# A change to a kernel

A Trainium2 kernel in raw Bass. Each change is traced through the code before it is run; then its result is given, and at the end why.

## The inputs

From the reference program:

~~~python
kernel_name = 'mk_adj_preln_d2_adj_r2_13f6dd'
~~~

The reference program's inputs, by name, type and shape:

~~~text
x: float32 [2048, 512]
adj: float32 [2048, 2048]
L0_gnn_adj_scaling_factor: float32 []
L0_gnn_weight: float32 [512, 512]
L0_gnn_wgt_alpha: float32 []
L0_gnn_act_alpha: float32 []
L0_gnn_act_alpha2: float32 []
~~~

## The kernel

This version passes the check below.

~~~python
import numpy as np
import concourse.bass as bass
from concourse import mybir
from contextlib import ExitStack
P = 128
N = 2048
D = 512
T = N // P
KD = D // P
W = N // 2
B = W // P
UNITS = 2 * T
PAIR = 2 * N
ACT_LEVELS = 2 ** 4 - 1
WGT_LEVELS = 2 ** 3 - 1
SA = 256.0
SG = 256.0
SZ = 32.0
GROUPS = (0, 2, 6, 10, T)
MAGIC = 1.5 * 2.0 ** 23
EPS = 1e-5
ACT_COPIES = 4
SPILL = 7
def gnn_kernel(nc, x, adj, adj_scale, weight, wgt_alpha, act_alpha, act_alpha2, out):
    f32, f16 = mybir.dt.float32, mybir.dt.float16
    ALU, ACT = mybir.AluOpType, mybir.ActivationFunctionType
    ds = bass.ds
    ctx = ExitStack()
    with ctx:
        def sb(name, cols, dt=f32):
            return ctx.enter_context(nc.sbuf_tensor(name, [P, cols], dt))
        def pb(name, cols, dt=f32):
            return ctx.enter_context(nc.psum_tensor(name, [P, cols], dt))
        def sem(name):
            return ctx.enter_context(nc.semaphore(name))
        z_dram = nc.dram_tensor("z_spill", [T - SPILL, P, 2 * D], f16, kind="Internal").ap()
        at = sb("at", T * PAIR, f16)
        feat = sb("feat", T * D)
        featp = feat[:, :].bitcast(f16)
        small = sb("small", T * D, f16)
        a_in = sb("a_in", 4 * W)
        split = sb("split", 2 * 2 * W, f16)
        tmp = sb("tmp", 2 * D)
        tmpp = tmp[:, :].bitcast(f16)
        ident = sb("ident", P, f16)
        mean_of = sb("mean_of", P)
        scal = sb("scal", 4)
        rec = sb("rec", 4)
        cst = sb("cst", 8)
        c_act, c_sup, c_out, c_wgt = cst[:, 0:1], cst[:, 1:2], cst[:, 2:3], cst[:, 3:4]
        pos_magic, b_wgt = cst[:, 4:5], cst[:, 5:6]
        st = sb("st", 8 * 6)
        mv = sb("mv", T * 2)
        mv3 = mv[:, :].rearrange("p (t two) -> p t two", two=2)
        agg = sb("agg", 2)
        pause = sb("pause", 1)
        mean = sb("mean", T)
        var = sb("var", 2 * T)
        inv = sb("inv", 2 * T)
        nt1 = sb("nt1", 2 * T)
        nt2 = sb("nt2", 2 * T)
        rowsum = sb("rowsum", UNITS)
        mask = sb("mask", T)
        rd = sb("rd", T)
        shift = sb("shift", T)
        cz = sb("cz", T)
        wstat = sb("wstat", 4)
        def late(tile, off, cols, dt):
            v = at[:, tile * PAIR + off:tile * PAIR + off + cols * (2 if dt == f32 else 1)]
            return v.bitcast(f32) if dt == f32 else v
        acc = late(15, 0, N, f32)
        w_raw = late(14, 0, KD * D, f32)
        w_int = late(13, 0, KD * D, f16)
        hq = [late(13, 2048 + 1024 * k, 2 * D, f16) for k in range(2)]
        xq = [late(12, 2048 * k, 2 * D, f32) for k in range(2)]
        sq = [late(11, 2048 * k, 2 * D, f32) for k in range(2)]
        hT = [late(10, 1024 * k, 2 * D, f16) for k in range(2)]
        ps_t = [pb(f"ps_t{k}", W, f16) for k in range(2)]
        ps_u = pb("ps_u", 2 * D)
        ps_uh = ps_u[:, :].bitcast(f16)
        ps_p = pb("ps_p", 2 * D)
        ps_m = pb("ps_m", D)
        def t_bank(q, part):
            return ps_t[part][:, :] if q % 2 == 0 else ps_uh[:, part * W:(part + 1) * W]
        def sup_banks(m):
            return ps_u if m % 2 == 0 else ps_p
        scal_in = sem("scal_in")
        w_in = [sem("w_in0"), sem("w_in1")]
        x_in = [sem(f"x_in{n}") for n in range(T // 2)]
        a_arr = [sem(f"a_arr{k}") for k in range(4)]
        x1_stored = sem("x1_stored")
        z_stored = [sem("z_stored0"), sem("z_stored1")]
        z_back = [sem(f"z_back{k}") for k in range(T - SPILL)]
        x1_back = [sem("x1_back0"), sem("x1_back1")]
        out_stored = [sem("out_stored0"), sem("out_stored1")]
        consts = sem("consts")
        chain = sem("chain")
        cst_ready = sem("cst_ready")
        var_ready = sem("var_ready")
        sd_ready = sem("sd_ready")
        wst_ready = sem("wst_ready")
        wst_ps = sem("wst_ps")
        w_scaled = sem("w_scaled")
        w_ready = sem("w_ready")
        c_wgt_ready = sem("c_wgt_ready")
        shift_ready = sem("shift_ready")
        xn_ready = sem("xn_ready")
        xq_ready = sem("xq_ready")
        hq_ready = sem("hq_ready")
        hT_ps = sem("hT_ps")
        hT_ready = sem("hT_ready")
        hT_moved = sem("hT_moved")
        sup_ps = sem("sup_ps")
        sup_out = sem("sup_out")
        sup_clamped = sem("sup_clamped")
        sq_ready = sem("sq_ready")
        hi_ready = sem("hi_ready")
        lo_ready = sem("lo_ready")
        thi_ps = sem("thi_ps")
        tlo_ps = sem("tlo_ps")
        athi = sem("athi")
        atlo = sem("atlo")
        acc_done = sem("acc_done")
        col_ps = sem("col_ps")
        prod_done = sem("prod_done")
        prod_free = sem("prod_free")
        gt_ready = sem("gt_ready")
        ghi = sem("ghi")
        g_ready = sem("g_ready")
        sum_ready = sem("sum_ready")
        shi = sem("shi")
        slo = sem("slo")
        half_used = sem("half_used")
        zhi = sem("zhi")
        y_done = sem("y_done")
        block = ctx.enter_context(nc.Block())
        adj_cols = adj.rearrange("(j p) c -> p j c", p=P)
        x_tiles = x.rearrange("(t p) d -> p t d", p=P)
        out_tiles = out.rearrange("(t p) d -> p t d", p=P)
        feat3 = feat[:, :].rearrange("p (t d) -> p t d", d=D)
        def unit_in(k):
            return a_in[:, k * W:(k + 1) * W]
        def part(k, lo):
            return split[:, (2 * k + lo) * W:(2 * k + lo + 1) * W]
        def at_half(r, lo, h):
            return at[:, ds(r * PAIR + lo * N + h * W, W)]
        def at_block(r, lo, j):
            return at[:, ds(r * PAIR + lo * N + j * P, P)]
        def g_part(t, lo):
            return featp[:, ds(t * 2 * D + lo * D, D)]
        def z_part(j, lo):
            if j < SPILL:
                return small[:, (2 * j + lo) * D:(2 * j + lo + 1) * D]
            return g_part(j - SPILL, lo)
        @block.sync
        def _(sp):
            def load_x(n):
                sp.dma_start(feat3[:, 2 * n:2 * n + 2, :], x_tiles[:, 2 * n:2 * n + 2, :]).then_inc(x_in[n], 16)
            for h in range(2):
                sp.dma_start(w_raw[:, 2 * h * D:2 * (h + 1) * D].rearrange("p (k d) -> p k d", d=D),
                             weight.rearrange("(k p) d -> p k d", p=P)[:, 2 * h:2 * h + 2, :]).then_inc(w_in[h], 16)
            load_x(0)
            load_x(1)
            for n, v in enumerate((adj_scale, wgt_alpha, act_alpha, act_alpha2)):
                sp.dma_start(scal[:, n:n + 1], v.partition_broadcast(P)).then_inc(scal_in, 16)
            for n in range(2, T // 2):
                load_x(n)
            def rows(lot, k):
                sp.dma_start(unit_in(k), adj[ds((2 * lot + k // 2) * P, P), (k % 2) * W:(k % 2 + 1) * W])\
                  .then_inc(a_arr[k], 16)
            for k in range(4):
                rows(0, k)
            with sp.Fori(1, UNITS // 4) as lot:
                for k in range(4):
                    sp.wait_ge(hi_ready, 4 * lot + k - 3)
                    sp.wait_ge(lo_ready, 4 * lot + k - 3)
                    sp.wait_ge(acc_done, 4 * lot + k - 3)
                    rows(lot, k)
            def store_x1(n, t, k):
                sp.wait_ge(prod_free, 2 + t + k)
                if not (isinstance(n, int) and n == 0):
                    sp.wait_ge(x1_stored, 16 * n)
                sp.dma_start(out_tiles[:, ds(t, k), :], feat3[:, ds(t, k), :]).then_inc(x1_stored, 16)
            store_x1(0, 0, 4)
            store_x1(1, 4, 4)
            def columns(lot, k):
                sp.dma_start(unit_in(k).rearrange("p (j c) -> p j c", c=P),
                             adj_cols[:, (k % 2) * B:(k % 2 + 1) * B, ds((2 * lot + k // 2) * P, P)])\
                  .then_inc(a_arr[k], 16)
            for k in range(4):
                sp.wait_ge(hi_ready, UNITS - 3 + k)
                sp.wait_ge(lo_ready, UNITS - 3 + k)
                sp.wait_ge(acc_done, UNITS - 3 + k)
                columns(0, k)
            with sp.Fori(0, 4) as k:
                store_x1(k + 2, 2 * k + 8, 2)
            def spill(m, n):
                sp.wait_ge(prod_free, 18 + m + 1)
                sp.dma_start(z_dram[ds(m - SPILL, 1), :, :].rearrange("a p d -> p (a d)"),
                             tmpp[:, n * 2 * D:(n + 1) * 2 * D]).then_inc(z_stored[n], 16)
            def sum_lot(c, last, spills):
                for k in range(4):
                    if not last:
                        sp.wait_ge(slo, 4 * c + k + 1)
                        columns(c + 1, k)
                    if spills and k == 1:
                        spill(2 * c - 1, 1)
                if spills:
                    spill(2 * c, 0)
            with sp.Fori(0, 4) as c:
                sum_lot(c, False, False)
            with sp.Fori(4, 7) as c:
                sum_lot(c, False, True)
            sum_lot(7, True, True)
            spill(T - 1, 1)
            for k in range(T - SPILL):
                m = SPILL + k
                sp.wait_ge(half_used, UNITS - 1 if k < B else UNITS)
                sp.wait_ge(z_stored[m % 2], 16 * ((m - SPILL) // 2 + 1))
                sp.dma_start(featp[:, k * 2 * D:(k + 1) * 2 * D], z_dram[k]).then_inc(z_back[k], 16)
            def load_x1(t, n):
                sp.dma_start(a_in[:, n * D:(n + 1) * D], out[ds(t * P, P), :]).then_inc(x1_back[n], 16)
            def store_out(t, n):
                sp.wait_ge(prod_free, 34 + t + 1)
                sp.dma_start(out[ds(t * P, P), :], a_in[:, (2 + n) * D:(3 + n) * D]).then_inc(out_stored[n], 16)
            sp.wait_ge(slo, UNITS)
            sp.wait_ge(x1_stored, 16 * 6)
            for n in range(2):
                load_x1(n, n)
            with sp.Fori(0, T // 2 - 1) as c:
                for n in range(2):
                    store_out(2 * c + n, n)
                    load_x1(2 * c + n + 2, n)
            for n in range(2):
                store_out(T - 2 + n, n)
            for n in range(2):
                sp.wait_ge(out_stored[n], 16 * (T // 2))
        @block.gpsimd
        def _(pool):
            nc.gpsimd.memset(mean_of[:, :], 1.0 / P).then_inc(consts, 1)
            nc.gpsimd.memset(ident[:, :], 0.0).then_inc(consts, 1)
            pool.wait_ge(consts, 2)
            nc.gpsimd.affine_select(out=ident[:, :], in_=ident[:, :], compare_op=ALU.not_equal, fill=1.0,
                                    base=0, pattern=[[-1, P]], channel_multiplier=1).then_inc(consts, 1)
            def accumulate(lot, k, first):
                half = acc[:, (k % 2) * W:(k % 2 + 1) * W]
                pool.wait_ge(a_arr[k], 16 * (lot + 1))
                if first and k < 2:
                    nc.gpsimd.tensor_scalar(half, unit_in(k), 0.0, 1.0, ALU.add, ALU.mult).then_inc(acc_done, 1)
                else:
                    pool.wait_ge(acc_done, 4 * lot + k - 1)
                    nc.gpsimd.tensor_tensor(half, half, unit_in(k), ALU.add).then_inc(acc_done, 1)
            def rows_out(n):
                pool.wait_ge(xq_ready, n + 1)
                if n >= 2:
                    pool.wait_ge(hT_ps, n - 1)
                nc.gpsimd.tensor_scalar(hq[n % 2], xq[n % 2], -MAGIC, 1.0, ALU.add, ALU.mult).then_inc(hq_ready, 1)
            def support_out(m):
                pool.wait_ge(sup_clamped, m + 1)
                nc.gpsimd.tensor_scalar(small[:, 2 * m * D:2 * (m + 1) * D], sq[m % 2], -MAGIC, 1.0,
                                        ALU.add, ALU.mult).then_inc(sq_ready, 1)
            for n in range(T // 2):
                rows_out(n)
                if n >= 3:
                    support_out(n - 3)
            for k in range(2):
                accumulate(0, k, True)
            for m in range(T // 2 - 3, T // 2):
                support_out(m)
            for k in (2, 3):
                accumulate(0, k, True)
            with pool.Fori(1, UNITS // 4) as lot:
                for k in range(4):
                    accumulate(lot, k, False)
        @block.scalar
        def _(act):
            def root(n, a, b):
                act.wait_ge(var_ready, n)
                nc.scalar.activation(nt1[:, a:b] if isinstance(a, int) else nt1[:, ds(a, b)],
                                     var[:, a:b] if isinstance(a, int) else var[:, ds(a, b)],
                                     ACT.Sqrt).then_inc(sd_ready, 1)
            def hi_rows(u, q, lot):
                act.wait_ge(a_arr[q % 4], 16 * (lot + 1))
                if not (isinstance(u, int) and u < 2):
                    act.wait_ge(thi_ps, u - 1)
                    act.wait_ge(lo_ready, u - 1)
                nc.scalar.activation(part(q % 2, 0), unit_in(q % 4), ACT.Copy, scale=SA,
                                     accum_out=rowsum[:, ds(u, 1)]).then_inc(hi_ready, 1)
            def hi_columns(u, r, q):
                act.wait_ge(thi_ps, u + 1)
                nc.scalar.activation(at_half(r, 0, q % 2), t_bank(q, 0), ACT.Copy).then_inc(athi, 1)
            def normalise(n):
                if 2 * n in GROUPS:
                    act.wait_ge(shift_ready, GROUPS.index(2 * n) + 1)
                if n >= 2:
                    act.wait_ge(hq_ready, n - 1)
                for t in (2 * n, 2 * n + 1):
                    last = nc.scalar.activation(xq[n % 2][:, (t % 2) * D:(t % 2 + 1) * D], feat[:, t * D:(t + 1) * D],
                                                ACT.Relu, bias=shift[:, t:t + 1], scale=rd[:, t:t + 1])
                last.then_inc(xn_ready, 1)
            def copy_transposes(m):
                act.wait_ge(hT_ps, m + 1)
                if m >= 2:
                    act.wait_ge(sup_ps, m - 1)
                nc.scalar.activation(hT[m % 2], ps_t[m % 2][:, :], ACT.Copy).then_inc(hT_ready, 1)
            def scale_support(m):
                act.wait_ge(sup_ps, m + 1)
                if m >= 2:
                    act.wait_ge(sq_ready, m - 1)
                nc.scalar.activation(sq[m % 2], sup_banks(m)[:, :], ACT.Identity,
                                     bias=pos_magic, scale=c_sup).then_inc(sup_out, 1)
            def group_root(g):
                root(g + 1, GROUPS[g] + (g > 0), GROUPS[g + 1] + 1)
            group_root(0)
            normalise(0)
            act.wait_ge(c_wgt_ready, 1)
            for h in range(2):
                half = w_raw[:, 2 * h * D:2 * (h + 1) * D]
                nc.scalar.activation(half, half, ACT.Identity, bias=b_wgt, scale=c_wgt).then_inc(w_scaled, 1)
                if h == 0:
                    group_root(1)
            normalise(1)
            copy_transposes(0)
            normalise(2)
            scale_support(0)
            copy_transposes(1)
            group_root(2)
            for n in range(3, T // 2):
                if n <= ACT_COPIES:
                    scale_support(n - 2)
                normalise(n)
                if n <= ACT_COPIES:
                    copy_transposes(n - 1)
                else:
                    scale_support(n - 2)
                if n == 4:
                    group_root(3)
            hi_rows(0, 0, 0)
            hi_rows(1, 1, 0)
            scale_support(T // 2 - 2)
            hi_columns(0, 0, 0)
            scale_support(T // 2 - 1)
            with act.Fori(0, (UNITS - 4) // 4) as b:
                for q in range(4):
                    u = 4 * b + q + 2
                    hi_rows(u, q + 2, b + (q + 2) // 4)
                    hi_columns(u - 1, 2 * b + (q + 1) // 2, q + 1)
            for u in (UNITS - 2, UNITS - 1):
                hi_rows(u, u % 4, u // 4)
                if u == UNITS - 1:
                    act.wait_ge(col_ps, 1)
                hi_columns(u - 1, (u - 1) // 2, u - 1)
            hi_columns(UNITS - 1, T - 1, 1)
            root(5, 0, T + 8)
            def g_hi(first, stored, tiles):
                act.wait_ge(x1_stored, stored)
                for n in range(tiles):
                    act.wait_ge(gt_ready, first + n + 1)
                    nc.scalar.activation(g_part(first + n, 0), tmp[:, (n % 2) * D:(n % 2 + 1) * D],
                                         ACT.Relu).then_inc(ghi, 1)
            def sum_hi(c, k):
                v = 4 * c + k
                act.wait_ge(sum_ready, v + 1)
                if not (isinstance(c, int) and v < 2):
                    act.wait_ge(half_used, v - 1)
                nc.scalar.activation(part(k % 2, 0), unit_in(k), ACT.Copy).then_inc(shi, 1)
            g_hi(0, 16, 4)
            root(6, T + 8, T + 10)
            sum_hi(0, 0)
            sum_hi(0, 1)
            with act.Fori(1, 3) as k:
                g_hi(4 * k, 32 * k, 4)
                root(6 + k, 2 * k + T + 8, 2)
            g_hi(12, 80, 2)
            root(9, T + 14, T + 16)
            g_hi(14, 96, 2)
            def z_hi(m, k, spilled):
                act.wait_ge(half_used, 2 * m + 2)
                if spilled == 2:
                    act.wait_ge(z_stored[k], 8 * (m - SPILL - 1 + k))
                dst = tmpp[:, k * 2 * D:k * 2 * D + D] if spilled else small[:, ds(m * 2 * D, D)]
                nc.scalar.activation(dst, ps_p[:, k * D:(k + 1) * D], ACT.Copy,
                                     scale=cz[:, ds(m, 1)]).then_inc(zhi, 1)
            def act_sums(c, first, spilled):
                if not first:
                    sum_hi(c, 0)
                    sum_hi(c, 1)
                    z_hi(2 * c - 1, 1, spilled)
                sum_hi(c, 2)
                sum_hi(c, 3)
                z_hi(2 * c, 0, spilled)
            act_sums(0, True, 0)
            with act.Fori(1, 4) as c:
                act_sums(c, False, 0)
            act_sums(4, False, 1)
            with act.Fori(5, T // 2) as c:
                act_sums(c, False, 2)
            z_hi(T - 1, 1, 2)
        @block.vector
        def _(dve):
            count = [0]
            def link_at(base, ins, fill=None):
                ins.then_inc(chain, 1)
                if fill:
                    fill()
                dve.wait_ge(chain, base + 1)
                return base + 1
            def link(ins, fill=None):
                count[0] = link_at(count[0], ins, fill)
            def newton(n, a, w, base, fill=()):
                fill = list(fill) + [None] * (5 - len(fill))
                s = (lambda t: t[:, ds(a, w)])
                dve.wait_ge(sd_ready, n)
                base = link_at(base, nc.vector.reciprocal(s(inv), s(nt1)), fill[0])
                base = link_at(base, nc.vector.tensor_tensor(s(nt2), s(inv), s(inv), ALU.mult), fill[1])
                base = link_at(base, nc.vector.tensor_tensor(s(nt2), s(nt2), s(var), ALU.mult), fill[2])
                base = link_at(base, nc.vector.tensor_scalar(s(nt2), s(nt2), -0.5, 1.5, ALU.mult, ALU.add), fill[3])
                return link_at(base, nc.vector.tensor_tensor(s(inv), s(inv), s(nt2), ALU.mult), fill[4])
            nc.vector.memset(pos_magic, MAGIC).then_inc(prod_free, 2)
            def bn(t):
                if t % 2 == 0:
                    dve.wait_ge(x_in[t // 2], 16)
                return nc.vector.bn_stats(st[:, 24 + 6 * (t % 4):30 + 6 * (t % 4)], feat[:, t * D:(t + 1) * D])
            def aggr(n, fill=None):
                for t in (2 * n, 2 * n + 1):
                    last = nc.vector.bn_aggr(mv[:, 2 * t:2 * t + 2], st[:, 24 + 6 * (t % 4):30 + 6 * (t % 4)])
                link(last, fill)
            def group_var(a, b):
                nc.vector.tensor_scalar(var[:, a + 1:b + 1], mv3[:, a:b, 1], EPS, None, ALU.add).then_inc(var_ready, 1)
            def group_scale(n, a, b, fill=()):
                skip = 1 if a else 0
                count[0] = newton(n, a + skip, b - a + 1 - skip, count[0], fill[:5])
                link(nc.vector.tensor_scalar(rd[:, a:b], inv[:, a + 1:b + 1], c_act, None, ALU.mult),
                     fill[5] if len(fill) > 5 else None)
                nc.vector.scalar_tensor_tensor(shift[:, a:b], mv3[:, a:b, 0], -1.0, rd[:, a:b],
                                               ALU.mult, ALU.mult).then_inc(shift_ready, 1)
            def quantise(n):
                dve.wait_ge(xn_ready, n + 1)
                nc.vector.tensor_scalar(xq[n % 2], xq[n % 2], float(ACT_LEVELS), MAGIC, ALU.min, ALU.add)\
                  .then_inc(xq_ready, 1)
            def copy_transposes(m):
                dve.wait_ge(hT_ps, m + 1)
                dve.wait_ge(sup_ps, m - 1)
                nc.vector.tensor_copy(hT[m % 2], ps_t[m % 2][:, :]).then_inc(hT_moved, 1)
            def clip_support(m):
                dve.wait_ge(sup_out, m + 1)
                nc.vector.tensor_scalar(sq[m % 2], sq[m % 2], MAGIC, MAGIC + ACT_LEVELS, ALU.max, ALU.min)\
                  .then_inc(sup_clamped, 1)
            def round_weights(h):
                half = w_raw[:, 2 * h * D:2 * (h + 1) * D]
                dve.wait_ge(w_scaled, h + 1)
                return nc.vector.tensor_scalar(half, half, MAGIC, MAGIC + WGT_LEVELS, ALU.add, ALU.min)
            def weights_out(h):
                nc.vector.tensor_scalar(w_int[:, 2 * h * D:2 * (h + 1) * D], w_raw[:, 2 * h * D:2 * (h + 1) * D],
                                        MAGIC - WGT_LEVELS, -MAGIC, ALU.max, ALU.add).then_inc(w_ready, 1)
            for k in range(KD):
                if k % 2 == 0:
                    dve.wait_ge(w_in[k // 2], 16)
                last = nc.vector.bn_stats(st[:, 6 * k:6 * k + 6], w_raw[:, k * D:(k + 1) * D])
            link(last)
            nc.vector.bn_aggr(wstat[:, 0:2], st[:, 0:6 * KD]).then_inc(wst_ready, 1)
            bn(0)
            dve.wait_ge(wst_ready, 1)
            dve.wait_ge(wst_ps, 1)
            link(nc.vector.tensor_tensor(wstat[:, 2:3], wstat[:, 0:1], ps_m[:, 0:1], ALU.subtract))
            nc.vector.scalar_tensor_tensor(wstat[:, 3:4], wstat[:, 2:3], wstat[:, 2:3], wstat[:, 1:2],
                                           ALU.mult, ALU.add).then_inc(wst_ready, 1)
            link(bn(1))
            aggr(0)
            dve.wait_ge(wst_ps, 2)
            nc.vector.tensor_scalar(var[:, 0:1], ps_m[:, 1:2], float(D * D) / float(D * D - 1), None, ALU.mult)
            group_var(GROUPS[0], GROUPS[1])
            dve.wait_ge(scal_in, 64)
            link(nc.vector.reciprocal(rec[:, :], scal[:, :]), lambda: bn(2))
            def scales():
                nc.vector.tensor_scalar(c_act, rec[:, 2:3], float(ACT_LEVELS), None, ALU.mult)
                nc.vector.tensor_scalar(c_sup, scal[:, 2:3], scal[:, 1:2], 1.0 / WGT_LEVELS, ALU.mult, ALU.mult)
                nc.vector.tensor_scalar(c_out, rec[:, 0:1], scal[:, 0:1], scal[:, 3:4], ALU.mult, ALU.mult)
            def more_scales():
                nc.vector.tensor_scalar(c_sup, c_sup, rec[:, 3:4], None, ALU.mult)
                nc.vector.tensor_scalar(c_out, c_out, 1.0 / (ACT_LEVELS * SA), None, ALU.mult)
            def weights_scale():
                nc.vector.tensor_scalar(c_wgt, inv[:, 0:1], rec[:, 1:2], float(WGT_LEVELS), ALU.mult, ALU.mult)
            group_scale(1, GROUPS[0], GROUPS[1], [scales, None, more_scales, None, None, weights_scale])
            link(bn(3))
            nc.vector.tensor_scalar(b_wgt, ps_m[:, 0:1], c_wgt, -1.0, ALU.mult, ALU.mult).then_inc(c_wgt_ready, 1)
            aggr(1, lambda: bn(4))
            link(bn(5))
            aggr(2)
            group_var(GROUPS[1], GROUPS[2])
            quantise(0)
            group_scale(2, GROUPS[1], GROUPS[2])
            round_weights(0)
            link(round_weights(1))
            weights_out(0)
            weights_out(1)
            quantise(1)
            bn(6)
            link(bn(7))
            aggr(3, lambda: bn(8))
            quantise(2)
            link(bn(9))
            aggr(4)
            group_var(GROUPS[2], GROUPS[3])
            group_scale(3, GROUPS[2], GROUPS[3], [lambda: bn(10)])
            clip_support(0)
            link(bn(11))
            aggr(5, lambda: bn(12))
            quantise(3)
            link(bn(13))
            aggr(6, lambda: bn(14))
            clip_support(1)
            link(bn(15))
            aggr(7)
            group_var(GROUPS[3], GROUPS[4])
            quantise(4)
            group_scale(4, GROUPS[3], GROUPS[4])
            for n in range(ACT_COPIES + 1, T // 2):
                quantise(n)
                copy_transposes(n - 1)
                clip_support(n - 3)
            copy_transposes(T // 2 - 1)
            def lo_rows(u, q):
                dve.wait_ge(hi_ready, u + 1)
                if not (isinstance(u, int) and u < 2):
                    dve.wait_ge(tlo_ps, u - 1)
                nc.vector.scalar_tensor_tensor(part(q % 2, 1), unit_in(q % 4), SA, part(q % 2, 0),
                                               ALU.mult, ALU.subtract).then_inc(lo_ready, 1)
            def lo_columns(u, r, q):
                dve.wait_ge(tlo_ps, u + 1)
                nc.vector.tensor_copy(at_half(r, 1, q % 2), t_bank(q, 1)).then_inc(atlo, 1)
            def x1_tile(r, bank, base):
                dve.wait_ge(prod_done, r + 1)
                xr = feat[:, ds(r * D, D)]
                nc.vector.scalar_tensor_tensor(xr, bank, c_out, xr, ALU.mult, ALU.add).then_inc(prod_free, 1)
                dve.wait_ge(prod_free, r + 3)
                nc.vector.memset(pause[:, :], 0.0)
                base = link_at(base, nc.vector.bn_stats(st[:, 0:6], xr))
                nc.vector.memset(pause[:, :], 0.0)
                base = link_at(base, nc.vector.bn_aggr(agg[:, :], st[:, 0:6]))
                nc.vector.tensor_copy(mean[:, ds(r, 1)], agg[:, 0:1])
                return link_at(base, nc.vector.tensor_scalar(var[:, ds(T + r, 1)], agg[:, 1:2], EPS, None, ALU.add))
            PER_TILE = 3
            def dve_rows(b, base):
                for q in range(4):
                    u = 4 * b + q + 2
                    lo_rows(u, q + 2)
                    lo_columns(u - 1, 2 * b + (q + 1) // 2, q + 1)
                    if q == 1 and not isinstance(b, int):
                        x1_tile(b - 1, ps_p[:, ds(((b - 1) % 2) * D, D)], base)
            lo_rows(0, 0)
            clip_support(T // 2 - 3)
            lo_rows(1, 1)
            clip_support(T // 2 - 2)
            lo_columns(0, 0, 0)
            clip_support(T // 2 - 1)
            dve_rows(0, None)
            base = count[0]
            with dve.Fori(1, (UNITS - 4) // 4) as b:
                dve_rows(b, base + PER_TILE * (b - 1))
            count[0] = base + PER_TILE * ((UNITS - 4) // 4 - 1)
            for u in (UNITS - 2, UNITS - 1):
                lo_rows(u, u)
                if u == UNITS - 1:
                    dve.wait_ge(col_ps, 1)
                lo_columns(u - 1, (u - 1) // 2, u - 1)
                if u == UNITS - 2:
                    count[0] = x1_tile(T // 2 - 2, ps_p[:, 0:D], count[0])
            lo_columns(UNITS - 1, T - 1, 1)
            rs3 = rowsum[:, :].rearrange("p (t two) -> p t two", two=2)
            link(nc.vector.tensor_tensor(nt2[:, 0:T], rs3[:, :, 0], rs3[:, :, 1], ALU.add))
            link(nc.vector.tensor_scalar(nt2[:, 0:T], nt2[:, 0:T], 0.5 / SA, 1.0, ALU.mult, ALU.add))
            link(nc.vector.scalar_tensor_tensor(nt2[:, 0:T], ps_m[:, 8:8 + T], 0.5 * P, nt2[:, 0:T],
                                                ALU.mult, ALU.add))
            link(nc.vector.tensor_scalar(mask[:, :], nt2[:, 0:T], 0.0, None, ALU.is_gt))
            link(nc.vector.tensor_scalar(var[:, 0:T], nt2[:, 0:T], 1e-30, None, ALU.max))
            count[0] = x1_tile(T // 2 - 1, ps_p[:, D:2 * D], count[0])
            nc.vector.memset(pause[:, :], 0.0).then_inc(var_ready, 1)
            count[0] = newton(5, 0, T + 8, count[0])
            link(nc.vector.tensor_tensor(inv[:, 0:T], inv[:, 0:T], mask[:, :], ALU.mult))
            link(nc.vector.tensor_scalar(cz[:, :], inv[:, 0:T], 0.5 * SZ / (SA * SG), None, ALU.mult))
            link(nc.vector.scalar_tensor_tensor(rd[:, 0:8], inv[:, T:T + 8], SG, inv[:, 0:8], ALU.mult, ALU.mult))
            def g_tiles(first, tiles):
                for a in range(0, tiles, 2):
                    for n in range(2):
                        t = first + a + n
                        if not (isinstance(first, int) and t < 2):
                            dve.wait_ge(g_ready, t - 1)
                        nc.vector.tensor_scalar(tmp[:, n * D:(n + 1) * D], feat[:, ds(t * D, D)],
                                                mean[:, ds(t, 1)], rd[:, ds(t, 1)],
                                                ALU.subtract, ALU.mult).then_inc(gt_ready, 1)
                    for n in range(2):
                        t = first + a + n
                        dve.wait_ge(ghi, t + 1)
                        nc.vector.scalar_tensor_tensor(g_part(t, 1), tmp[:, n * D:(n + 1) * D], 0.0, g_part(t, 0),
                                                       ALU.max, ALU.subtract).then_inc(g_ready, 1)
            def x1_pair(k, base):
                r = 2 * k + 8
                for n in range(2):
                    base = x1_tile(r + n, ps_p[:, n * D:(n + 1) * D], base)
                nc.vector.memset(pause[:, :], 0.0).then_inc(var_ready, 1)
                base = newton(6 + k, T + r, 2, base)
                return link_at(base, nc.vector.scalar_tensor_tensor(
                    rd[:, ds(r, 2)], inv[:, ds(T + r, 2)], SG, inv[:, ds(r, 2)], ALU.mult, ALU.mult))
            PER_PAIR = 12
            def sum_unit(c, k, diag_half, base):
                i, h = 2 * c + k // 2, k % 2
                u = unit_in(k)
                dve.wait_ge(a_arr[k], 16 * (UNITS // 4 + c + 1))
                dve.wait_ge(athi, UNITS)
                base = link_at(base, nc.vector.scalar_tensor_tensor(u, u, SA, at_half(i, 0, h), ALU.mult, ALU.add))
                last = nc.vector.tensor_tensor(u, u, at_half(i, 1, h), ALU.add)
                if h == diag_half:
                    base = link_at(base, last)
                    diag = a_in[:, ds(k * W + (i - B * h) * P, P)]
                    last = nc.vector.scalar_tensor_tensor(diag, ident[:, :], 2 * SA, diag, ALU.mult, ALU.add)
                last.then_inc(sum_ready, 1)
                return base
            def sum_lo(c, k):
                dve.wait_ge(shi, 4 * c + k + 1)
                nc.vector.tensor_tensor(part(k % 2, 1), unit_in(k), part(k % 2, 0), ALU.subtract).then_inc(slo, 1)
            g_tiles(0, 4)
            base = x1_pair(0, count[0])
            assert base == count[0] + PER_PAIR
            dve.wait_ge(consts, 3)
            base = sum_unit(0, 0, 0, base)
            base = sum_unit(0, 1, 0, base)
            sum_lo(0, 0)
            sum_lo(0, 1)
            with dve.Fori(1, 3) as k:
                g_tiles(4 * k, 4)
                x1_pair(k, base + PER_PAIR * (k - 1))
            base = base + 2 * PER_PAIR
            g_tiles(12, 2)
            base = x1_pair(3, base)
            g_tiles(14, 2)
            def z_lo(m, k, spilled):
                dve.wait_ge(zhi, m + 1)
                if spilled:
                    hi, lo = tmpp[:, k * 2 * D:k * 2 * D + D], tmpp[:, k * 2 * D + D:(k + 1) * 2 * D]
                else:
                    hi, lo = small[:, ds(m * 2 * D, D)], small[:, ds(m * 2 * D + D, D)]
                nc.vector.scalar_tensor_tensor(lo, ps_p[:, k * D:(k + 1) * D], cz[:, ds(m, 1)], hi,
                                               ALU.mult, ALU.subtract).then_inc(prod_free, 1)
            def dve_sums(c, first, spilled, diag_half, base):
                if not first:
                    base = sum_unit(c, 0, diag_half, base)
                    base = sum_unit(c, 1, diag_half, base)
                    sum_lo(c, 0)
                base = sum_unit(c, 2, diag_half, base)
                if not first:
                    sum_lo(c, 1)
                    z_lo(2 * c - 1, 1, spilled)
                base = sum_unit(c, 3, diag_half, base)
                sum_lo(c, 2)
                sum_lo(c, 3)
                z_lo(2 * c, 0, spilled)
                return base
            PER_LOT = 6
            base = dve_sums(0, True, False, 0, base)
            with dve.Fori(1, 4) as c:
                dve_sums(c, False, False, 0, base + PER_LOT * (c - 1))
            base = base + 3 * PER_LOT
            with dve.Fori(4, T // 2) as c:
                dve_sums(c, False, True, 1, base + PER_LOT * (c - 4))
            z_lo(T - 1, 1, True)
            def out_tile(c, n):
                t = 2 * c + n
                dve.wait_ge(y_done, t + 1)
                dve.wait_ge(x1_back[n], 16 * (c + 1))
                if not (isinstance(c, int) and c == 0):
                    dve.wait_ge(out_stored[n], 16 * c)
                nc.vector.scalar_tensor_tensor(a_in[:, (2 + n) * D:(3 + n) * D], ps_p[:, n * D:(n + 1) * D],
                                               1.0 / (SA * SZ), a_in[:, n * D:(n + 1) * D],
                                               ALU.mult, ALU.add).then_inc(prod_free, 1)
            for n in range(2):
                out_tile(0, n)
            with dve.Fori(1, T // 2) as c:
                for n in range(2):
                    out_tile(c, n)
        @block.tensor
        def _(pe):
            pe.wait_ge(consts, 3)
            for n, col in enumerate((0, 3)):
                pe.wait_ge(wst_ready, n + 1)
                nc.tensor.matmul(ps_m[:, n:n + 1], mean_of[:, :], wstat[:, col:col + 1], start=True, stop=True)\
                  .then_inc(wst_ps, 1)
            def wait_copied(m):
                if m < ACT_COPIES:
                    pe.wait_ge(hT_ready, m + 1)
                else:
                    pe.wait_ge(hT_moved, m - ACT_COPIES + 1)
            def support(m):
                wait_copied(m)
                if m >= 2:
                    pe.wait_ge(sup_out, m - 1)
                ps = sup_banks(m)
                for t in range(2):
                    for k in range(KD):
                        last = nc.tensor.matmul(ps[:, t * D:(t + 1) * D],
                                                hT[m % 2][:, (t * KD + k) * P:(t * KD + k + 1) * P],
                                                w_int[:, k * D:(k + 1) * D], start=(k == 0), stop=(k == KD - 1))
                last.then_inc(sup_ps, 1)
            def transpose_rows(n):
                pe.wait_ge(hq_ready, n + 1)
                if n >= 2:
                    wait_copied(n - 2)
                for k in range(2 * KD):
                    last = nc.tensor.transpose(ps_t[n % 2][:, k * P:(k + 1) * P], hq[n % 2][:, k * P:(k + 1) * P],
                                               ident[:, :])
                last.then_inc(hT_ps, 1)
            transpose_rows(0)
            pe.wait_ge(w_ready, 2)
            support(0)
            for n in (1, 2):
                transpose_rows(n)
                support(n)
            transpose_rows(3)
            for n in range(4, T // 2):
                transpose_rows(n)
                support(n - 1)
            def turn(u, q):
                for lo, ready, freed, done in ((0, hi_ready, athi, thi_ps), (1, lo_ready, atlo, tlo_ps)):
                    pe.wait_ge(ready, u + 1)
                    if not (isinstance(u, int) and u < 2):
                        pe.wait_ge(freed, u - 1)
                    for k in range(B):
                        last = nc.tensor.transpose(t_bank(q, lo)[:, k * P:(k + 1) * P],
                                                   part(q % 2, lo)[:, k * P:(k + 1) * P], ident[:, :])
                    last.then_inc(done, 1)
            wait_copied(T // 2 - 1)
            turn(0, 0)
            support(T // 2 - 1)
            pe.wait_ge(sup_out, T // 2 - 1)
            turn(1, 1)
            pe.wait_ge(sup_out, T // 2)
            pe.wait_ge(sq_ready, T // 2)
            def layer0(r, bank, js):
                if js[0] == 0:
                    pe.wait_ge(prod_free, r + 1)
                    pe.wait_ge(athi, 2 * r + 2)
                    pe.wait_ge(atlo, 2 * r + 2)
                for j in js:
                    for lo in range(2):
                        last = nc.tensor.matmul(bank, at_block(r, lo, j),
                                                small[:, j * D:(j + 1) * D],
                                                start=(j == 0 and lo == 0), stop=(j == T - 1 and lo == 1))
                if js[-1] == T - 1:
                    last.then_inc(prod_done, 1)
            with pe.Fori(0, (UNITS - 4) // 4) as b:
                for q in range(4):
                    turn(4 * b + q + 2, q)
                    layer0(b, ps_p[:, ds((b % 2) * D, D)], list(range(4 * q, 4 * q + 4)))
            turn(UNITS - 2, 0)
            layer0(T // 2 - 1, ps_p[:, D:2 * D], list(range(0, 8)))
            turn(UNITS - 1, 1)
            pe.wait_ge(acc_done, UNITS)
            for j in range(T):
                last = nc.tensor.matmul(ps_m[:, 8 + j:9 + j], acc[:, j * P:(j + 1) * P], mean_of[:, 0:1],
                                        start=True, stop=True)
            last.then_inc(col_ps, 1)
            layer0(T // 2 - 1, ps_p[:, D:2 * D], list(range(8, T)))
            with pe.Fori(T // 4, T // 2) as c:
                for k in range(2):
                    layer0(2 * c + k, ps_p[:, k * D:(k + 1) * D], list(range(T)))
            def second(c, k, first):
                v, i, n = 4 * c + k, 2 * c + k // 2, k // 2
                if k % 2 == 0:
                    pe.wait_ge(prod_free, T + 1 + i)
                pe.wait_ge(slo, v + 1)
                for b in range(B):
                    j = (k % 2) * B + b
                    if first:
                        pe.wait_ge(g_ready, j + 1)
                    for lo, g_lo in ((0, 0), (0, 1), (1, 0)):
                        last = nc.tensor.matmul(ps_p[:, n * D:(n + 1) * D], part(k % 2, lo)[:, b * P:(b + 1) * P],
                                                g_part(j, g_lo), start=(j == 0 and lo + g_lo == 0),
                                                stop=(j == T - 1 and lo == 1))
                last.then_inc(half_used, 1)
            for k in range(4):
                second(0, k, k < 2)
            with pe.Fori(1, T // 2) as c:
                for k in range(4):
                    second(c, k, False)
            def third(c, n, first):
                i = 2 * c + n
                pe.wait_ge(prod_free, 2 * T + 1 + i)
                for j in range(T):
                    if first and j >= SPILL:
                        pe.wait_ge(z_back[j - SPILL], 16)
                    for lo, z_lo in ((0, 0), (0, 1), (1, 0)):
                        last = nc.tensor.matmul(ps_p[:, n * D:(n + 1) * D], at_block(i, lo, j), z_part(j, z_lo),
                                                start=(j == 0 and lo + z_lo == 0), stop=(j == T - 1 and lo == 1))
                last.then_inc(y_done, 1)
            third(0, 0, True)
            third(0, 1, False)
            with pe.Fori(1, T // 2) as c:
                for n in range(2):
                    third(c, n, False)
_INS = ["x", "adj", "L0_gnn_adj_scaling_factor", "L0_gnn_weight", "L0_gnn_wgt_alpha", "L0_gnn_act_alpha",
        "L0_gnn_act_alpha2"]
def kernel(**inputs):
    import concourse.bacc as bacc
    from concourse.bass_utils import run_bass_kernel_spmd
    nc = bacc.Bacc("TRN2", target_bir_lowering=False, num_devices=1)
    arrays, args = {}, []
    for name in _INS:
        a = np.ascontiguousarray(inputs[name])
        if a.ndim == 0:
            a = a.reshape(1)
        arrays[f"in_{name}"] = a
        args.append(nc.dram_tensor(f"in_{name}", a.shape, mybir.dt.from_np(a.dtype), kind="ExternalInput").ap())
    args.append(nc.dram_tensor("out_0", (N, D), mybir.dt.float32, kind="ExternalOutput").ap())
    gnn_kernel(nc, *args)
    r = run_bass_kernel_spmd(nc, [arrays], core_ids=[0])
    return r.results[0]["out_0"]
~~~

## The check

Each version is built for the chip and then run in the instruction-level simulator with its race detector on. The run must end, and the outputs must be finite and agree with the reference within bounds. A version can fail by a data race, a semaphore race, a deadlock, NaN or inf, wrong values, a read of memory that it has not written, or a refusal by the build. The simulator fills memory that was never written with NaN and refuses most reads of bytes that still belong to an earlier tile.

## Change 1, to the kernel above

~~~diff
--- before.py
+++ after.py
@@ -80,6 +80,7 @@
         ps_uh = ps_u[:, :].bitcast(f16)
         ps_p = pb("ps_p", 2 * D)
         ps_m = pb("ps_m", D)
+        ps_idle = pb("ps_idle", P)
         def t_bank(q, part):
             return ps_t[part][:, :] if q % 2 == 0 else ps_uh[:, part * W:(part + 1) * W]
         def sup_banks(m):
@@ -685,6 +686,9 @@
                 pe.wait_ge(wst_ready, n + 1)
                 nc.tensor.matmul(ps_m[:, n:n + 1], mean_of[:, :], wstat[:, col:col + 1], start=True, stop=True)\
                   .then_inc(wst_ps, 1)
+            def keep_warm(products):
+                for _ in range(products):
+                    nc.tensor.matmul(ps_idle[:, 0:P], mean_of[:, :], mean_of[:, :], start=True, stop=True)
             def wait_copied(m):
                 if m < ACT_COPIES:
                     pe.wait_ge(hT_ready, m + 1)
@@ -709,13 +713,18 @@
                     last = nc.tensor.transpose(ps_t[n % 2][:, k * P:(k + 1) * P], hq[n % 2][:, k * P:(k + 1) * P],
                                                ident[:, :])
                 last.then_inc(hT_ps, 1)
+            keep_warm(26)
             transpose_rows(0)
+            keep_warm(8)
             pe.wait_ge(w_ready, 2)
             support(0)
             for n in (1, 2):
                 transpose_rows(n)
+                keep_warm(3)
                 support(n)
+                keep_warm(4)
             transpose_rows(3)
+            keep_warm(4)
             for n in range(4, T // 2):
                 transpose_rows(n)
                 support(n - 1)
~~~

### Trace

1. Hunks in order.
 - Hunk 1 adds `ps_idle = pb("ps_idle", P)`, a PSUM tensor of [128, 128] fp32.
 - Hunk 2 adds `keep_warm(products)`, a Python loop of matmuls that write `ps_idle[:, 0:P]` and read `mean_of` as both operands. It has no `then_inc`.
 - Hunk 3 calls it before and after `transpose_rows(0)` (26 and 8), twice in each trip of `for n in (1, 2)` (3 and 4), and after `transpose_rows(3)` (4). It touches the PE stream only.

2. Does PSUM still hold everything? Per partition, `ps_t0` and `ps_t1` are W = 1024 f16, which is 2048 B each. `ps_u` and `ps_p` are 1024 fp32, which is 4096 B each. `ps_m` is 512 fp32, which is 2048 B. The sum is 2·2048 + 2·4096 + 2048 = 14336 B, exactly 7 banks. `ps_idle` adds 512 B, for 14848 B of 16384 B. Even padded to a bank, it makes 8 of 8. SBUF does not grow.

3. Which bank does `ps_idle` occupy? Every earlier tensor is a whole number of banks, and `ps_idle` comes last. In declaration order it begins at byte 14336, the start of the eighth bank. The Trainium skill's PSUM page says that a `start=True` matmul clears written bits over the whole 2 KiB bank for the quadrants written. Could that break an open group? `ps_p`, `ps_u` and `ps_m` have no byte in bank 7, so no bits of theirs are cleared. The output is 512 B in one bank, within the one-bank rule.

4. Are the operands legal? `mean_of` is `sb("mean_of", P)`, fp32 [128, 128] in SBUF. As lhsT it gives K = 128, M = 128; as rhs it gives N = 128. The output is [128, 128] fp32 in PSUM. Both operands share a dtype, and the shape agrees. Both operands may be one buffer, since both are reads.

5. Who writes `mean_of` before the first read? Pool does `memset(mean_of[:, :], 1.0 / P).then_inc(consts, 1)`, then the ident memset with +1, then `pool.wait_ge(consts, 2)` and the `affine_select` with +1. PE starts with `pe.wait_ge(consts, 3)`, above all calls. The value 3 needs all three increments, so the memset has completed. No later line writes `mean_of`; the acc column products only read it. There is neither a RAW nor a WAR hazard.

6. Do the unsignalled writes to `ps_idle` race with each other? There are 26 in a row, then 8, 3, 4, 3, 4, 4, all issued by PE. The tensor-engine page states that matmuls start and complete in program order, with only weight loads pulled ahead. All use the full array, so there are no differing row tiles. Each overwrites the same region in order. No ScalarE or VectorE instruction names `ps_idle`, so there is no bank conflict and no unwritten read.

7. Could a pulled-ahead weight load matter? The weights of the first idle product are `mean_of`, complete since `consts` = 3. For `transpose_rows(0)` the load follows `pe.wait_ge(hq_ready, 1)` exactly as before. The idle products produce nothing that a later operand reads.

8. Do increments stay on the right instruction? In `transpose_rows`, `last.then_inc(hT_ps, 1)` closes before `keep_warm` is reached. In `support`, `last.then_inc(sup_ps, 1)` likewise. `keep_warm` binds no `last`. Totals are unchanged: `hT_ps` ends at 8, `sup_ps` at 8, `wst_ps` at 2.

9. Do the placements cut an accumulation group? `support(n)` runs its k = 0..3 loops whole for both halves, and the calls sit outside it. For n = 1: transposes into `ps_t[1]`, 3 idle, `support(1)` into `ps_p`, 4 idle. For n = 2: `ps_t[0]` after `wait_copied(0)`, 3 idle, `support(2)` into `ps_u` after `sup_out` ≥ 1, 4 idle. Then `transpose_rows(3)` and 4 idle, followed by n = 4..7 unchanged.

10. Can the delay create a cycle? The idle products wait on nothing and hold no buffer that another engine wants. PE merely reaches its next wait later. `pe.wait_ge(w_ready, 2)` is monotone: DVE gives two increments and nothing clears it. ACT and DVE waits on `hT_ps` and `sup_ps` are of the ≥ kind and are met later, not missed.

11. Did any unsynchronised access rely on PE being fast or slow? `ps_m[:, 0:1]` is read by DVE after `wst_ps` ≥ 1, and again for `b_wgt` later. The second matmul writes column 1 only after `wst_ready` = 2, which DVE raises after its first read. The idle work stays out of that bank, so DVE's later reads of `ps_m` meet no new PE write there.

12. Could a value change? `ps_idle` would hold 1/128 everywhere, finite, and no output consumes it. The numbers in hT, small and at come from the same instructions with the same operands.

13. Weighing: the riskiest new access is the repeated `start=True` write into `ps_idle`. It is closed by its own eighth bank and PE's in-order completion, with its source guarded by `pe.wait_ge(consts, 3)`. No fault was found on any schedule. The forecast is that the version passes, with only a small residue for the build's handling of a never-read PSUM tensor.

Verdict before the run: it passes the check (chance of passing: 96 in 100).

### Result

The version passed the check.

## Why change 1 passed

A near version failed with a data race:

~~~text
PsumBankConflict: PSUM bank conflict (core 0): DVE READ(ps_m) and the earlier PE WRITE(ps_m) both use PSUM bank 6, partitions 0-31, and nothing orders them: the earlier instruction is PE instruction #12 and engine DVE is only synchronized with PE instructions through #2.
Prior Instruction I-2116 :  PE Matmult out=[dt.float32@ps_m_set+128:[[512, 128], [1, 128]]] in=[dt.float32@mean_of_set:[[128, 128], [1, 128]], dt.float32@mean_of_set:[[128, 128], [1, 128]]] start_tensor_calc=True stop_tensor_calc=True tile_size=(128, 128) tile_position=(0, 0) 
[cut]
~~~

From that version to this one:

~~~diff
--- before.py
+++ after.py
@@ -81,4 +81,5 @@
         ps_p = pb("ps_p", 2 * D)
         ps_m = pb("ps_m", D)
+        ps_idle = pb("ps_idle", P)
         def t_bank(q, part):
             return ps_t[part][:, :] if q % 2 == 0 else ps_uh[:, part * W:(part + 1) * W]
@@ -688,5 +689,5 @@
             def keep_warm(products):
                 for _ in range(products):
-                    nc.tensor.matmul(ps_m[:, P:2 * P], mean_of[:, :], mean_of[:, :], start=True, stop=True)
+                    nc.tensor.matmul(ps_idle[:, 0:P], mean_of[:, :], mean_of[:, :], start=True, stop=True)
             def wait_copied(m):
                 if m < ACT_COPIES:
~~~

The place most likely to break is VectorE's reads of `ps_m` early in the kernel: `wstat[:, 0:1], ps_m[:, 0:1]`, then `ps_m[:, 1:2]` for `var[:, 0:1]`, then `ps_m[:, 0:1]` again for `b_wgt`. These wait on `wst_ps` at most 2, which covers only the two statistics matmuls. `keep_warm(26)` follows them on the PE at once and signals nothing. The first read is still ordered: the PE passes `pe.wait_ge(wst_ready, n + 1)` for the second statistics matmul only after that read is done. Nothing orders the `var` and `b_wgt` reads with the idle products.

The line that keeps this right is `ps_idle = pb("ps_idle", P)`. The declared PSUM tensors fill 14336 B, seven banks, so the 512 B tensor most likely takes the eighth. No other engine names it.

In the near version the idle products wrote `ps_m[:, P:2 * P]`. Those columns are disjoint from the ones VectorE reads, yet the message reports a conflict in bank 6, partitions 0-31, between a DVE read and PE instruction #12, with DVE synchronized only through #2. #1 and #2 are likely the statistics matmuls and #12 one of the 26. The message does not name the reading instruction; likely it is the `var` or the `b_wgt` line.

The rule comes from the message and the PSUM skill page: two engines must be ordered per bank and quadrant, not per address. The page says that such an overlap raises `PSUM_COLLISION` on the chip; this kernel was not run there.

The trace in hindsight. The forecast was right. Step 11 decided it: it named the later `b_wgt` read of `ps_m` (it did not list the `ps_m[:, 1:2]` read for `var`) and closed VectorE's later reads with "The idle work stays out of that bank"; step 2 gave the bank count and step 6 showed that no ScalarE or VectorE instruction names `ps_idle`. Recounting gives 14336 B plus 512 B, idle calls of 26, 8, 3, 4, 3, 4, 4, eight increments each of `hT_ps` and `sup_ps`, and an idle result of 1/128. The bank of `ps_idle` in step 3 rested on declaration order, an assumption about the allocator; the near version's bank 6 for `ps_m` fits it. The result settles the doubt about the build accepting a PSUM tensor that is never read.

To carry over. When filler matmuls without a semaphore are added, check that their PSUM bank, not just their columns, is one that no other engine accesses unordered with them.
